# A change to a kernel

A Trainium2 kernel in raw Bass. Each change is traced through the code before it is run; then its result is given, and at the end why.

## The inputs

The reference program's inputs, by name, type and shape:

~~~text
x: float32 [16, 128, 128]
ctx_2048: float32 [16, 128, 256]
itok_Bx1_68_817: int32 [16, 1]
mask_BxS2_if0: int32 [16, 128]
mask_BxS2_fk1: float32 [16, 128]
g_xattn: float32 [4]
g_ffn: float32 [4]
L0_xattn_b: float32 [128]
L0_ffn_Wg: float32 [8, 128]
L0_ffn_bg: float32 [8]
L0_ffn_W1: float32 [8, 512, 128]
L0_ffn_b1: float32 [8, 512]
L0_ffn_W3: float32 [8, 512, 128]
L0_ffn_b3: float32 [8, 512]
L0_ffn_W2: float32 [8, 128, 512]
L0_ffn_b2: float32 [8, 128]
L1_xattn_W_in: float32 [128, 128]
L1_xattn_b_in: float32 [128]
L1_xattn_g_res: float32 [128]
L1_xattn_g_init: float32 [256]
L1_ffn_w1_w: float32 [512, 128]
L1_ffn_w1_s: float32 [512]
L1_ffn_w2_w: float32 [512, 128]
L1_ffn_w2_s: float32 [512]
L1_ffn_h1_w: float32 [512, 512]
L1_ffn_h1_s: float32 [512]
L1_ffn_h2_w: float32 [512, 512]
L1_ffn_h2_s: float32 [512]
L1_ffn_w3_w: float32 [128, 512]
L1_ffn_w3_s: float32 [128]
L2_xattn_W_src: float32 [256, 256]
L2_xattn_b_src: float32 [256]
L2_xattn_W_tgt: float32 [128, 128]
L2_xattn_b_tgt: float32 [128]
L2_xattn_W_out: float32 [128, 256]
L2_xattn_b_out: float32 [128]
L2_ffn_Wg: float32 [128, 8]
L2_ffn_bg: float32 [8]
L2_ffn_W1: float32 [8, 128, 512]
L2_ffn_b1: float32 [8, 512]
L2_ffn_W2: float32 [8, 512, 128]
L2_ffn_b2: float32 [8, 128]
L2_ffn_gamma: float32 [128]
L2_ffn_beta: float32 [128]
L3_xattn_w_qkv: float32 [384, 128]
L3_xattn_w_proj: float32 [128, 128]
L3_xattn_b_proj: float32 [128]
L3_ffn_router_w: float32 [128, 8]
L3_ffn_router_b: float32 [8]
L3_ffn_we_gate: float32 [8, 128, 128]
L3_ffn_we_up: float32 [8, 128, 128]
L3_ffn_we_down: float32 [8, 128, 128]
~~~

## The kernel

This version passes the check below. Parts that the changes do not touch are left out, as marked.

~~~python
from contextlib import ExitStack
import numpy as np
import concourse.bass as bass
from concourse import mybir
F32 = mybir.dt.float32
F32R = mybir.dt.float32r
I32 = mybir.dt.int32
U32 = mybir.dt.uint32
ALU = mybir.AluOpType
ACT = mybir.ActivationFunctionType
AX = mybir.AxisListType
NBAT = 16
# ... lines 13 to 17 left out
WS_COLS = [("Wg0", 32), ("Wg2", 32), ("Wr3", 32), ("Win", 128), ("Wsrc", 512), ("Wtgt", 128),
           ("Wout", 256), ("Wqkv", 384), ("Wproj", 128)]
VC_COLS = [("b1", 32), ("b3", 32), ("b2", 8), ("w1s", 4), ("w2s", 4), ("h1s", 4), ("h2s", 4), ("w3s", 1),
# ... lines 21 to 23 left out
CP_COLS = [("ident", 128), ("tri", 128), ("dec", 128), ("iota", 128), ("ones", 128), ("iop", 1),
# ... lines 25 to 39 left out
        self.sem = ctx.enter_context(nc.semaphore("s_" + name))
# ... lines 41 to 45 left out
        self.sem = ctx.enter_context(nc.semaphore("s_" + name))
# ... lines 47 to 52 left out
class Names:
# ... lines 54 to 62 left out
    def done(self, name, n):
        s = self(name)
        s.base += n
        if name not in self.OWN:
            self.free.append(self.made.pop(name))
def heads4(ap):
    return ap.rearrange("p (g k) -> p g k", g=4)
class Kernel:
    def __init__(self, nc, ctx, A, out):
        self.nc, self.ctx, self.A, self.out = nc, ctx, A, out
        self.sig = Names(nc, ctx)
# ... lines 74 to 100 left out
        self.ident = self.cp("ident")
# ... lines 102 to 117 left out
    def wt(self, n, a=0, b=None):
        s, e = WSP[n]
        return self.WS[:, s + a:(s + b if b is not None else e)]
# ... lines 121 to 133 left out
    def unused(self, bank, n):
        for _ in range(n):
            self.nc.tensor.transpose(self.PS[bank][:, 0:128], self.ident, self.ident)
    def turn4(self, pe, T, src):
        for G in range(4):
            i = pe.transpose(T[:, 128 * G:128 * G + 128], src[:, 128 * G:128 * G + 128], self.ident)
# ... lines 140 to 150 left out
        nc, A, sig = self.nc, self.A, self.sig
# ... lines 152 to 198 left out
class Heads:
    beside = False
    def __init__(self, K, st, tag, HD, NB, NV, extra=0):
        self.K, self.HD, self.NB, self.NV = K, HD, NB, NV
# ... lines 203 to 215 left out
        self.ON = sb(st, f"ON{tag}", [128, 2, 160])
# ... lines 217 to 222 left out
        K = self.K
# ... lines 224 to 226 left out
        pool, K, HD, po = self.K.nc.gpsimd, self.K, self.HD, self.K.po
# ... lines 228 to 232 left out
    def act_values(self):
        act, K, HD, n = self.K.nc.scalar, self.K, self.HD, self.NV * self.WO // 128
# ... lines 235 to 239 left out
        act.copy(v[:, :, HD:HD + 1], ones[:, 0:4 * n].unsqueeze(2)).then_inc(K.sig("sums_made").sem, 1)
    def counts(self):
        n, f = NBAT, NBAT * self.P
        return {"qc": 1, "sums_made": 1, "s1": f, "m1": f, "nm_turned": n, "nmt": n, "s2": f, "ee": f, "pv": n, "ot": n, "o_turned": n,
                "on": n, "part": self.parted} | {f"q{i}": 16 * 4 for i in range(4)} | {f"qm{i}": 16 * 4 for i in range(4)}
# ... lines 245 to 267 left out
    def sp_largest(self, b):
        sp, sig = self.K.nc.sync, self.K.sig
        sp.wait_ge(*sig("nmt")(b + 1))
        row = self.QT[31:128:32, b % 4, :]
        sp.dma_start(row.rearrange("u (g q) -> u g q", g=self.NG), self.NMT[:, b % 2, :]).then_inc(sig(f"qm{b % 4}").sem, 16)
    def queries_in(self, b):
        return self.K.sig(f"q{b % 4}")(16 * (b // 4 + 1))
# ... lines 275 to 280 left out
    def turn(self, T, src, n):
        pe = self.K.nc.tensor
        for g in range(n):
            ins = pe.transpose(T[:, 128 * g:128 * g + 128], src[:, 128 * g:128 * g + 128], self.K.ident)
        return ins
    def pe_largest(self, b, T):
        pe, sig = self.K.nc.tensor, self.K.sig
        pe.wait_ge(*sig("m1")(self.fills(b + 1)))
        return pe.transpose(T[0:self.NH, :], self.NM[:, b % 4, :], self.K.ident)
    def pe_scores(self, p, b1, moving, b3, keys):
        pe, sig, K = self.K.nc.tensor, self.K.sig, self.K
        do1, do3 = 0 <= b1 < NBAT, 0 <= b3 < NBAT
        n1, n3 = self.fills(b1) + p, self.fills(b3) + p
        if do1:
            if p == 0:
                pe.wait_ge(*self.queries_in(b1))
# ... lines 297 to 336 left out
        pe, sig, NB = self.K.nc.tensor, self.K.sig, self.NB
# ... lines 338 to 347 left out
        pe, sig = self.K.nc.tensor, self.K.sig
        pe.wait_ge(*sig("ot")(b + 1))
        self.turn(T, self.OT[:, b % 2, 0:self.WO], self.NH // 4).then_inc(sig("o_turned").sem, 1)
    def act_largest(self, b, T):
        act, sig = self.K.nc.scalar, self.K.sig
        act.wait_ge(*sig("nm_turned")(b + 1))
        if b >= 2:
            act.wait_ge(*self.largest_in(b - 2))
        return act.copy(self.NMT[:, b % 2, :], T[0:self.NH, :])
    def act_exp(self, b, p):
        act, sig = self.K.nc.scalar, self.K.sig
# ... lines 359 to 363 left out
    def act_gather(self, b):
        act, sig = self.K.nc.scalar, self.K.sig
# ... lines 366 to 368 left out
        act.copy(self.OT[:, b % 2, 0:self.WO], self.K.PS[4][:, 0:self.WO]).then_inc(sig("ot").sem, 1)
    def dve_max(self, b, p):
        dve, sig, src = self.K.nc.vector, self.K.sig, self.K.SA[:, :]
        nm = self.NM[:, b % 4, :]
        if p == 0 and b >= 4:
            dve.wait_ge(*sig("nm_turned")(b - 3))
# ... lines 375 to 384 left out
    def dve_out(self, b, T):
        dve, sig, dv, NH, HD = self.K.nc.vector, self.K.sig, self.K.dv, self.NH, self.HD
        o3 = self.rows(T[:, 0:self.WO])
        on = self.ON[:, b % 2, :]
        rc = on[:, 128:128 + NH].unsqueeze(2)
# ... lines 390 to 392 left out
        dve.tensor_tensor(on[:, 0:128].rearrange("p (h d) -> p h d", d=HD), o3[:, :, 0:HD],
                          rc.to_broadcast([128, NH, HD]), ALU.mult).then_inc(sig("on").sem, 1)
    def pe_keys_in(self, b):
        raise NotImplementedError
class Heads0(Heads):
    def pe_keys_in(self, b):
        pe, sig = self.K.nc.tensor, self.K.sig
        pe.wait_ge(*sig(f"keys_in{b // 4}")(16))
# ... lines 401 to 404 left out
class Heads2(Heads):
    def pe_keys_in(self, b):
        pe, sig = self.K.nc.tensor, self.K.sig
        pe.wait_ge(*sig(f"keys_in{b % 4}")(16 * (b // 4 + 1)))
        if b == 0:
            pe.wait_ge(*sig("key_masks")(16 * 4))
class Heads3(Heads):
    beside = True
    def pe_keys_in(self, b):
        pe, sig = self.K.nc.tensor, self.K.sig
        pe.wait_ge(*sig(f"keys_in{b % 4}")(16 * (b // 4 + 1)))
        if b % 4 == 0:
            pe.wait_ge(*sig(f"context_in{b // 4}")(16))
class Attn0:
    LAST = NBAT + 3
    def __init__(self, K, st, early):
        self.K, self.early = K, early
# ... lines 422 to 430 left out
        self.H = Heads0(K, st, "0", 8, 1, 4)
# ... lines 432 to 434 left out
        K = self.K
# ... lines 436 to 438 left out
    def counts(self):
        n = NBAT
        return self.H.counts() | {"stats": n, "xn1": n, "x_turned": n, "qcc": n, "vv": n, "x_done": n,
                                  "key_masks": 16 * 16} | {f"kx{i}": 1 for i in range(2)} | \
            {"bm": 1, "itok": 16, "b0": 16} | {f"{n}{i}": 16 for n in ("x", "ctx") for i in range(1, 4)} | \
            {f"dep{n}": 4 for n in ("", "_eq", "_count", "_cb", "_sc", "_mix", "_mt", "_uu", "_sum", "_ms", "_rs")} | {f"keys_in{i}": 16 for i in range(4)}
# ... lines 445 to 447 left out
    def sp_keys(self, g):
        K, sig, sp = self.K, self.K.sig, self.K.nc.sync
# ... lines 450 to 454 left out
        sp.dma_start(self.KT[0:128:4, c:c + 4, :], K.A["keys"][:, 4 * g:4 * g + 4, :]).then_inc(sig(f"keys_in{g}").sem, 16)
    def sp_masks(self, b0, b1):
        K, sig, sp = self.K, self.K.sig, self.K.nc.sync
# ... lines 458 to 461 left out
    def sp(self):
        K, H, sig, sp = self.K, self.H, self.K.sig, self.K.nc.sync
# ... lines 464 to 469 left out
        for s in range(0, self.LAST + 1):
            b2 = s - 2
# ... lines 472 to 494 left out
            if 0 <= b2 < NBAT:
                H.sp_largest(b2)
# ... lines 497 to 499 left out
    def pe(self):
        K, H, sig, pe = self.K, self.H, self.K.sig, self.K.nc.tensor
        A, B, C = (K.PS[i][:, :] for i in (5, 6, 7))
        read_a, read_b, read_c = [], [], [sig("bidx")(1)]
        for s in range(0, self.LAST + 1):
            b1, b2, b3, b4 = s - 1, s - 2, s - 3, s - 4
# ... lines 506 to 508 left out
            if s < NBAT:
                for r in read_a:
                    pe.wait_ge(*r)
                pe.wait_ge(*sig("xn1")(s + 1))
                pe.transpose(A[:, 0:128], self.XN[:, s % 2, :], K.ident).then_inc(sig("x_turned").sem, 1)
                read_a = [sig("qcc")(s + 1)]
            if 0 <= b2 < NBAT:
                for r in read_c:
                    pe.wait_ge(*r)
                H.pe_largest(b2, C[:, 0:128]).then_inc(sig("nm_turned").sem, 1)
                read_c = [sig("nmt")(b2 + 1)]
# ... lines 520 to 525 left out
            if 0 <= b4 < NBAT:
                for r in read_a:
                    pe.wait_ge(*r)
                H.pe_out(b4, A)
                read_a = [sig("on")(b4 + 1)]
            g, part = self.stage(s - 1)
            if 0 <= g < NGRP:
                for r in read_c:
                    pe.wait_ge(*r)
                if part == 0:
                    pe.wait_ge(*sig("dep_eq")(g + 1))
                    pe.matmul(C, K.cp("ones"), self.EQ[:, :], start=True, stop=True).then_inc(sig("dep_count").sem, 1)
                    read_c = [sig("dep_cb")(g + 1)]
                elif part == 1:
                    pe.wait_ge(*sig("dep_sc")(g + 1))
                    pe.matmul(C, K.cp("dec"), self.SC[:, :], start=True, stop=True).then_inc(sig("dep_mix").sem, 1)
                    read_c = [sig("dep_mt")(g + 1)]
                else:
                    pe.wait_ge(*sig("dep_mt")(g + 1))
                    pe.wait_ge(*sig("dep_uu")(g + 1))
                    for i in range(4):
                        c = slice(128 * i, 128 * i + 128)
                        ins = pe.matmul(C[:, c], self.MT[:, c], self.UU[:, c], start=True, stop=True)
                    ins.then_inc(sig("dep_sum").sem, 1)
                    read_c = [sig("dep")(g + 1)]
            read_b = self.early.pe(s, read_b)
    def act(self):
        K, H, sig, act = self.K, self.H, self.K.sig, self.K.nc.scalar
        A, C = K.PS[5][:, :], K.PS[7][:, :]
        for s in range(0, self.LAST + 1):
            b2, b3, b4 = s - 2, s - 3, s - 4
            if 0 <= b3 < NBAT:
                H.act_exp(b3, 0)
            if s < NBAT:
                act.wait_ge(*sig("x_turned")(s + 1))
                if s >= 2:
                    act.wait_ge(*H.queries_in(s - 2))
                act.copy(self.QC[:, s % 2, :], A[:, 0:128]).then_inc(sig("qcc").sem, 1)
# ... lines 564 to 566 left out
            if 0 <= b2 < NBAT:
                H.act_largest(b2, C[:, 0:128]).then_inc(sig("nmt").sem, 1)
# ... lines 569 to 573 left out
            if 0 <= g < NGRP and part == 1:
# ... lines 575 to 577 left out
                act.copy(self.MT[:, :], C).then_inc(sig("dep_mt").sem, 1)
            self.early.act(s)
    def dve_masks(self):
        K, sig, dve, dv = self.K, self.K.sig, self.K.nc.vector, self.K.dv
# ... lines 582 to 589 left out
    def dve(self):
        K, H, sig, dve, dv = self.K, self.H, self.K.sig, self.K.nc.vector, self.K.dv
        A, B, C = (K.PS[i][:, :] for i in (5, 6, 7))
# ... lines 593 to 599 left out
        for s in range(0, self.LAST + 1):
# ... lines 601 to 612 left out
            if 0 <= g < NGRP:
                self.dve_depool_read(g, part, C)
            if 0 <= b4 < NBAT:
# ... lines 616 to 618 left out
                dve.wait_ge(*sig("on")(b4 + 1))
                dve.scalar_tensor_tensor(out=K.X[:, b4, :], in0=H.ON[:, b4 % 2, 0:128], scalar=K.TG[:, 0:1],
# ... lines 621 to 632 left out
        K, sig, dve, dv, SQ = self.K, self.K.sig, self.K.nc.vector, self.K.dv, self.K.SQ
# ... lines 634 to 640 left out
        K, sig, pool, po = self.K, self.K.sig, self.K.nc.gpsimd, self.K.po
# ... lines 642 to 658 left out
        K, sig, dve, dv = self.K, self.K.sig, self.K.nc.vector, self.K.dv
# ... lines 660 to 673 left out
        K, sig, dve, dv = self.K, self.K.sig, self.K.nc.vector, self.K.dv
# ... lines 675 to 688 left out
        K, sig, dve = self.K, self.K.sig, self.K.nc.vector
# ... lines 690 to 697 left out
        K, sig, dve, dv = self.K, self.K.sig, self.K.nc.vector, self.K.dv
# ... lines 699 to 720 left out
        K, sig, pool = self.K, self.K.sig, self.K.nc.gpsimd
# ... lines 722 to 727 left out
        K, H, sig, pool = self.K, self.H, self.K.sig, self.K.nc.gpsimd
# ... lines 729 to 751 left out
class Features:
    def __init__(self, K, XB, banks):
        self.K, self.XB, self.banks = K, XB, banks
    def dve_normal(self, g, n, slot):
        K = self.K
# ... lines 757 to 760 left out
        K, pe = self.K, self.K.nc.tensor
        pe.wait_ge(*K.sig("xn")(n))
        K.turn4(pe, T, self.XB[g]).then_inc(K.sig("xn_turned").sem, 1)
    def act_hi(self, n, g, T):
        K, act = self.K, self.K.nc.scalar
        act.wait_ge(*K.sig("xn_turned")(n))
        act.copy(K.XTh[:, 512 * g:512 * g + 512], T).then_inc(K.sig("xt_hi").sem, 1)
    def dve_lo(self, n, g, T):
        K, dve, c = self.K, self.K.nc.vector, slice(512 * g, 512 * g + 512)
        dve.wait_ge(*K.sig("xt_hi")(n))
        dve.tensor_tensor(K.XTl[:, c], T, K.XTh[:, c].bitcast(F32), ALU.subtract).then_inc(K.sig("xt_lo").sem, 1)
class Early:
    def __init__(self, K, st, tag, raw0, src, WN, parts, behind, bank):
        self.K, self.raw0, self.src, self.WN, self.parts = K, raw0, src, WN, parts
# ... lines 775 to 786 left out
        K, dve, dv, st = self.K, self.K.nc.vector, self.K.dv, self.K.ST[:, 5 + g, :]
# ... lines 788 to 794 left out
        K, pool, po = self.K, self.K.nc.gpsimd, self.K.po
# ... lines 796 to 804 left out
        K, act = self.K, self.K.nc.scalar
# ... lines 806 to 811 left out
        K, pe = self.K, self.K.nc.tensor
        pe.wait_ge(*K.sig("xn")(g + 1))
        K.turn4(pe, T, self.XNB[:, g, :]).then_inc(K.sig("xn_turned").sem, 1)
    def act_hi(self, g, T):
        K, act = self.K, self.K.nc.scalar
        act.wait_ge(*K.sig("xn_turned")(g + 1))
        act.copy(K.XTh[:, 512 * g:512 * g + 512], T).then_inc(K.sig("xt_hi").sem, 1)
    def dve_lo(self, g, T):
        K, dve, c = self.K, self.K.nc.vector, slice(512 * g, 512 * g + 512)
# ... lines 821 to 834 left out
        K, dve = self.K, self.K.nc.vector
# ... lines 836 to 848 left out
        K, pool = self.K, self.K.nc.gpsimd
# ... lines 850 to 856 left out
class Router:
    TILES = 23
    def __init__(self, K, st, tag, raw0, wname, bname, gate, tgcol, behind, bank, chunks):
        self.K, self.tag, self.raw0, self.gate, self.tgcol, self.behind = K, tag, raw0, gate, tgcol, behind
# ... lines 861 to 897 left out
    def act_hi(self, c):
        K, act = self.K, self.K.nc.scalar
# ... lines 900 to 902 left out
        act.copy(hi, src).then_inc(K.sig("w_hi").sem, 1)
    def lo(self, eng, c):
        K = self.K
# ... lines 906 to 909 left out
        K, sp, sig = self.K, self.K.nc.sync, self.K.sig
# ... lines 911 to 917 left out
        K, sp, sig = self.K, self.K.nc.sync, self.K.sig
# ... lines 919 to 942 left out
        K, pe, sig = self.K, self.K.nc.tensor, self.K.sig
# ... lines 944 to 948 left out
    def pe_logits(self, g, freed):
        K, pe, sig = self.K, self.K.nc.tensor, self.K.sig
# ... lines 951 to 955 left out
        for i in range(4):
            ins = pe.matmul(self.T[:, 8 * i:8 * i + 8], self.XT[:, 128 * i:128 * i + 128], K.wt(self.wname)[:, 0:8],
# ... lines 958 to 961 left out
        K, pe, sig = self.K, self.K.nc.tensor, self.K.sig
# ... lines 963 to 972 left out
        K, pe, sig, n = self.K, self.K.nc.tensor, self.K.sig, 2 * h + j + 1
# ... lines 974 to 984 left out
        K, pe, sig, T, sel = self.K, self.K.nc.tensor, self.K.sig, self.T, self.SEL[0:64, h, 0:self.TILES]
# ... lines 986 to 1003 left out
        K, act, sig = self.K, self.K.nc.scalar, self.K.sig
# ... lines 1005 to 1012 left out
    def act_turned(self, g):
        K, act, sig = self.K, self.K.nc.scalar, self.K.sig
# ... lines 1015 to 1017 left out
        act.copy(self.XT[:, :], self.T).then_inc(sig("r_xt").sem, 1)
# ... lines 1019 to 1024 left out
        K, sig, dve = self.K, self.K.sig, self.K.nc.vector
# ... lines 1026 to 1029 left out
        sig, dve, op = self.K.sig, self.K.nc.vector, self.dve_small
# ... lines 1031 to 1046 left out
        sig, dve, op, rm, b = self.K.sig, self.K.nc.vector, self.dve_small, self.RM, slice(8 * h, 8 * h + 8)
# ... lines 1048 to 1058 left out
        K, sig, dve, op = self.K, self.K.sig, self.K.nc.vector, self.dve_small
# ... lines 1060 to 1071 left out
        K, sig, dve, op = self.K, self.K.sig, self.K.nc.vector, self.dve_small
# ... lines 1073 to 1088 left out
        K, sig, dve, n = self.K, self.K.sig, self.K.nc.vector, 2 * h + j
# ... lines 1090 to 1097 left out
        K, sig, dve, n = self.K, self.K.sig, self.K.nc.vector, 2 * h + j + 1
# ... lines 1099 to 1110 left out
        K, sig, dve, T, n = self.K, self.K.sig, self.K.nc.vector, self.T, self.TILES
# ... lines 1112 to 1117 left out
        K, dve, sig, dv = self.K, self.K.nc.vector, self.K.sig, self.K.dv
# ... lines 1119 to 1149 left out
        K, pool, sig = self.K, self.K.nc.gpsimd, self.K.sig
# ... lines 1151 to 1157 left out
        K, pool, po, sig = self.K, self.K.nc.gpsimd, self.K.po, self.K.sig
# ... lines 1159 to 1178 left out
        K, pool, sig = self.K, self.K.nc.gpsimd, self.K.sig
# ... lines 1180 to 1182 left out
        K, pool, sig, n = self.K, self.K.nc.gpsimd, self.K.sig, 2 * h + j
# ... lines 1184 to 1196 left out
        K = self.K
# ... lines 1198 to 1208 left out
        K = self.K
# ... lines 1210 to 1219 left out
class Experts:
    def __init__(self, K, st, early, tag, wname, bname, gate, chunks, NW, NC):
        self.K, self.early_part, self.tag, self.raw0, self.src, self.WN = K, early, tag, early.raw0, early.src, early.WN
# ... lines 1223 to 1250 left out
        K, sp, sig = self.K, self.K.nc.sync, self.K.sig
# ... lines 1252 to 1277 left out
        K = self.K
# ... lines 1279 to 1285 left out
        K, dve = self.K, self.K.nc.vector
# ... lines 1287 to 1292 left out
        K, pe = self.K, self.K.nc.tensor
# ... lines 1294 to 1298 left out
    def act_logits(self, g, T):
        K, act = self.K, self.K.nc.scalar
        act.wait_ge(*K.sig("logits")(g + 1))
        act.copy(self.LT[32 * g:32 * g + 32, :], T[0:32, :]).then_inc(K.sig("lt").sem, 1)
    def pe_logits_turn(self, T):
        K, pe = self.K, self.K.nc.tensor
# ... lines 1305 to 1309 left out
        K, sig, dve, dv = self.K, self.K.sig, self.K.nc.vector, self.K.dv
# ... lines 1311 to 1364 left out
        K, pool = self.K, self.K.nc.gpsimd
        pool.wait_ge(*K.sig("w_diff")(1))
        pool.tensor_tensor(self.RM[:, 4, :], K.EXPB[:, :], self.RM[:, 3, :], ALU.pow).then_inc(K.sig("w_pow").sem, 1)
    def pe_weights(self, T):
        K, pe = self.K, self.K.nc.tensor
        pe.wait_ge(*K.sig("cw")(1))
        pe.transpose(T[:, 0:128], self.O1[:, :], K.ident).then_inc(K.sig("c_turned").sem, 1)
    def act_weights(self, T):
        K, act = self.K, self.K.nc.scalar
        act.wait_ge(*K.sig("c_turned")(1))
        act.copy(self.CTT[:, :], T[:, 0:128]).then_inc(K.sig("ctt").sem, 1)
# ... lines 1376 to 1382 left out
        K, sig, dve = self.K, self.K.sig, self.K.nc.vector
# ... lines 1384 to 1388 left out
class Routed:
# ... lines 1390 to 1392 left out
        self.K, self.R, tag = K, router, router.tag
# ... lines 1394 to 1495 left out
    def pe_turn(self, t):
# ... lines 1497 to 1500 left out
        pe.transpose(K.PS[7][:, 0:128], self.XG[:, t % 4, :], K.ident).then_inc(sig("xt_done").sem, 1)
    def act_hi(self, t):
# ... lines 1503 to 1506 left out
        act.copy(self.XH[:, t % 2, :], K.PS[7][:, 0:128]).then_inc(sig("xh").sem, 1)
# ... lines 1508 to 1592 left out
    def dve(self):
# ... lines 1594 to 1596 left out
        for i in range(self.NT + 3):
            if 0 <= i - 2 < self.NT:
                self.dve_units(i - 2)
            if 0 <= i - 3:
                self.dve_result(i - 3)
# ... lines 1602 to 1645 left out
    def dve_result(self, t):
        K, dve, sig = self.K, self.K.nc.vector, self.K.sig
        dve.wait_ge(*sig("second")(t + 1))
        if t >= 3:
            dve.wait_ge(*self.stored(t - 3))
        dve.tensor_copy(self.Y[:, t % 3, :], self.ybank(t)[:, 0:128]).then_inc(*K.dv.up())
        dve.wait_ge(*K.dv.now())
        dve.tensor_tensor(self.Y[:, t % 3, :], self.ybank(t)[:, 128:256], self.Y[:, t % 3, :], ALU.add).then_inc(sig("y").sem, 1)
class Routed0(Routed):
# ... lines 1655 to 1720 left out
    def act_more(self, a, b):
        K, act, sig = self.K, self.K.nc.scalar, self.K.sig
        for c in range(a, b):
# ... lines 1724 to 1728 left out
            act.copy(hi, src).then_inc(sig("w2_hi").sem, 1)
# ... lines 1730 to 1789 left out
class Routed2(Routed):
# ... lines 1791 to 1818 left out
    def act_units(self, t):
# ... lines 1820 to 1823 left out
        act.copy(self.SH[:, t % 2, :], K.PS[4 + t % 2][:, :]).then_inc(sig("sh").sem, 1)
# ... lines 1825 to 1841 left out
class Experts3(Experts):
# ... lines 1843 to 1926 left out
    def act(self):
# ... lines 1928 to 1943 left out
        for g in range(NGRP):
            act.wait_ge(*sig("second")(N - 3 + g))
            act.copy(self.acc(g), self.ybank(g)).then_inc(sig("fin").sem, 1)
# ... lines 1947 to 2013 left out
class Lead:
# ... lines 2015 to 2057 left out
    def act_hi(self, n):
# ... lines 2059 to 2062 left out
        act.copy(self.XH, self.T).then_inc(K.sig("l_hi").sem, 1)
# ... lines 2064 to 2083 left out
class Mlp:
# ... lines 2085 to 2195 left out
    def act_w1(self, n0, n1):
        K, sig, act = self.K, self.K.sig, self.K.nc.scalar
        for n in range(n0, n1):
# ... lines 2199 to 2201 left out
            act.copy(self.W1H[:, 352 * n:352 * n + 352], K.raw(self.raw0 + k)[:, m:m + 352]).then_inc(sig("w1_hi").sem, 1)
# ... lines 2203 to 2322 left out
class Projected:
# ... lines 2324 to 2330 left out
    def dve_result(self, b, T, col):
        K, sig, dve = self.K, self.K.sig, self.K.nc.vector
        dve.wait_ge(*sig("outp")(b + 1))
        dve.wait_ge(*sig("x_biased")(b + 1))
        dve.scalar_tensor_tensor(out=K.X[:, b, :], in0=T, scalar=K.TG[:, col:col + 1],
                                 in1=K.X[:, b, :], op0=ALU.mult, op1=ALU.add).then_inc(sig("x_done").sem, 1)
class Attn2(Projected):
    LAST = NBAT + 4
    BIAS = "bout"
    def __init__(self, K, st, early):
# ... lines 2341 to 2351 left out
        self.KQ = sb(st, "KQ4", [128, 2, 2, 128])
# ... lines 2353 to 2357 left out
        pool.tensor_scalar(K.wt("Wtgt"), K.wt("Wtgt"), 0.25, 1.0, ALU.mult, ALU.mult)
        pool.tensor_scalar(self.BQ[:, :], K.vc("bq"), 0.25, 1.0, ALU.mult, ALU.mult).then_inc(sig("quarter").sem, 1)
    def counts(self):
        n = NBAT
        return self.H.counts() | {"stats": n, "vv": n, "xn1": n, "x_biased": n, "x_turned": n, "ft": n, "kq": n, "kqc": n,
                                  "quarter": 1, "kx": 1, "neg": 1, "key_masks": 64,
                                  "proj": n, "tv": n, "outp": n, "x_done": n, "pv": n + 1,
                                  "ot": n + 1, "fk": 32} | {f"keys_in{i}": 16 * 4 for i in range(4)}
    def sp(self):
# ... lines 2367 to 2373 left out
        for s in range(0, self.LAST + 1):
            b1 = s - 1
            if s < NBAT:
                sp.wait_ge(*sig("kqc")(s + 1))
# ... lines 2378 to 2381 left out
                H.sp_rows(self.KT[0:128:2, s, :], self.KQ[:, s % 2, 0, :], sig(f"keys_in{s % 4}").sem)
                H.sp_queries(s, self.KQ[:, s % 2, 1, :])
# ... lines 2384 to 2386 left out
    def pe(self):
        K, H, sig, pe = self.K, self.H, self.K.sig, self.K.nc.tensor
        A, B, C, O = (K.PS[i][:, :] for i in (5, 6, 7, 4))
        ws, wo = K.wt("Wsrc"), K.wt("Wout")
        read_a, read_b, read_c, read_o = [], [sig("quarter")(1)], [], []
        self.pe_turns(0)
        read_a = [sig("ft")(1)]
        for s in range(0, self.LAST + 1):
            b1, b3, b4, b5 = (s - i for i in (1, 3, 4, 5))
# ... lines 2396 to 2398 left out
            if s < NBAT:
# ... lines 2400 to 2402 left out
                for i in range(2):
                    pe.matmul(B[:, 0:128], ws[:, 256 * i:256 * i + 128], fc[:, 128 * i:128 * i + 128], start=(i == 0), stop=(i == 1))
                pe.matmul(B[:, 128:256], K.wt("Wtgt"), f, start=True, stop=True).then_inc(sig("kq").sem, 1)
                read_b = [sig("kqc")(s + 1)]
            H.pe_scores(0, b1, moving, b3, keys)
            if 0 <= b4:
                for r in read_o:
                    pe.wait_ge(*r)
                if 0 <= b5:
                    pe.wait_ge(*sig("on")(b5 + 1))
                    ins = pe.transpose(O[:, 256:384], H.ON[:, b5 % 2, 0:128], K.ident)
# ... lines 2414 to 2418 left out
            if s + 1 < NBAT:
                for r in read_a:
                    pe.wait_ge(*r)
                self.pe_turns(s + 1)
                read_a = [sig("ft")(s + 2)]
            for r in read_c:
                pe.wait_ge(*r)
            read_c = []
            if s < NBAT:
                for i in range(2):
                    ins = pe.matmul(C[:, 0:128], fc[:, 128 * i:128 * i + 128], ws[:, 256 * i + 128:256 * i + 256],
                                    start=(i == 0), stop=(i == 1))
                ins.then_inc(sig("proj").sem, 1)
                read_c.append(sig("tv")(s + 1))
            if 0 <= b5:
                pe.wait_ge(*sig("ot")(b4 + 1))
                pe.matmul(C[:, 128:256], self.FT[:, b5 % 7, :], wo[:, 0:128], start=True, stop=False)
                pe.matmul(C[:, 128:256], H.OT[:, b4 % 2, 256:384], wo[:, 128:256], start=False,
                          stop=True).then_inc(sig("outp").sem, 1)
                read_c.append(sig("x_done")(b5 + 1))
            if 0 <= b4 < NBAT:
                pe.wait_ge(*sig("ot")(b4 + 1))
                H.pe_out(b4, C[:, 256:512])
                read_c.append(sig("on")(b4 + 1))
            if 0 <= b1 < NBAT:
                for r in read_a:
                    pe.wait_ge(*r)
                H.pe_largest(b1, A[:, 384:512]).then_inc(sig("nm_turned").sem, 1)
                read_a = [sig("nmt")(b1 + 1)]
            read_b = self.early.pe(s, read_b)
    def pe_turns(self, s):
# ... lines 2450 to 2452 left out
        for i in range(2):
            pe.transpose(A[:, 128 * i:128 * i + 128], K.CTX[:, s, 128 * i:128 * i + 128], K.ident)
        pe.wait_ge(*sig("xn1")(s + 1))
        pe.transpose(A[:, 256:384], self.XN[:, s % 2, :], K.ident).then_inc(sig("x_turned").sem, 1)
    def act(self):
        K, H, sig, act = self.K, self.H, self.K.sig, self.K.nc.scalar
        A, O = K.PS[5][:, :], K.PS[4][:, :]
        self.act_features(0)
        for s in range(0, self.LAST + 1):
            b1, b3, b4, b5 = (s - i for i in (1, 3, 4, 5))
            if 0 <= b4:
                c = slice(0 if b4 < NBAT else 256, 384 if 0 <= b5 else 256)
# ... lines 2465 to 2467 left out
                if b5 >= 2:
                    act.wait_ge(*sig("outp")(b5 - 1))
                act.copy(H.OT[:, b4 % 2, c], O[:, c]).then_inc(sig("ot").sem, 1)
# ... lines 2471 to 2474 left out
            if 0 <= b1 < NBAT:
                H.act_largest(b1, A[:, 384:512]).then_inc(sig("nmt").sem, 1)
            self.early.act(s)
    def act_features(self, s):
        K, sig, act, A = self.K, self.K.sig, self.K.nc.scalar, self.K.PS[5][:, :]
        act.wait_ge(*sig("x_turned")(s + 1))
        if s >= 7:
            act.wait_ge(*sig("outp")(s - 6))
        if s >= 2:
            act.wait_ge(*sig("proj")(s - 1))
        act.copy(self.FC[:, s % 2, :], A[:, 0:256])
        act.copy(self.FT[:, s % 7, :], A[:, 256:384]).then_inc(sig("ft").sem, 1)
    def dve_rows(self, b, T):
        K, sig, dve = self.K, self.K.sig, self.K.nc.vector
        dve.wait_ge(*sig("kq")(b + 1))
        if b == 0:
            dve.wait_ge(*sig("fk")(32))
        if b >= 2:
            dve.wait_ge(*sig(f"keys_in{(b - 2) % 4}")(16 * ((b - 2) // 4 + 1)))
            dve.wait_ge(*self.H.queries_in(b - 2))
        dve.scalar_tensor_tensor(out=self.KQ[:, b % 2, 0, :], in0=T[:, 0:128], scalar=K.vc("bk"), in1=self.FK[:, b, :],
                                 op0=ALU.add, op1=ALU.mult)
        dve.scalar_tensor_tensor(out=self.KQ[:, b % 2, 1, :], in0=T[:, 128:256], scalar=self.BQ[:, :], in1=self.FK[:, b, :],
                                 op0=ALU.add, op1=ALU.mult).then_inc(sig("kqc").sem, 1)
    def dve(self):
        K, H, sig, dve, dv = self.K, self.H, self.K.sig, self.K.nc.vector, self.K.dv
        B, C = K.PS[6][:, :], K.PS[7][:, :]
# ... lines 2502 to 2506 left out
        for s in range(0, self.LAST + 1):
            b1, b4, b5 = s - 1, s - 4, s - 5
            if s < NBAT:
                self.dve_rows(s, B)
# ... lines 2511 to 2516 left out
            elif 0 <= b5:
                dve.wait_ge(*sig("outp")(b5 + 1))
            if s < NBAT:
                dve.wait_ge(*sig("proj")(s + 1))
                if s >= 2:
                    dve.wait_ge(*sig("vv")(s - 1))
                dve.tensor_tensor(self.TV[:, s % 2, :], C[:, 0:128], K.br("bsrc")[:, 128:256], ALU.add).then_inc(sig("tv").sem, 1)
            if 0 <= b4 < NBAT:
                H.dve_out(b4, C[:, 256:512])
            if 0 <= b5:
                self.dve_result(b5, C[:, 128:256], 2)
# ... lines 2528 to 2543 left out
class Attn3(Projected):
    LAST = NBAT + 4
    BIAS = "bproj"
    def __init__(self, K, st, early):
# ... lines 2548 to 2551 left out
        self.UT = sb(st, "UT6", [128, 2, 128])
        self.KQ = sb(st, "KQ6", [128, 2, 256])
# ... lines 2554 to 2572 left out
        pool.wait_ge(*sig("e_stats")(b + 1))
        pool.tensor_scalar(rs, K.ST[:, slot, 1:2], 1.0, LN_EPS, ALU.mult, ALU.add).then_inc(*po.up())
        pool.wait_ge(*po.now())
        pool.tensor_tensor(rs, rs, K.HALF[:, 0:1], ALU.pow).then_inc(sig("e_rsqrt").sem, 1)
    def dve_mixed(self, b):
        K, sig, dve, dv, slot = self.K, self.K.sig, self.K.nc.vector, self.K.dv, (4, 8)[b % 2]
        r = K.DEP[:, b, :]
        dve.wait_ge(*sig("e_rsqrt")(b + 1))
        dve.scalar_tensor_tensor(out=r, in0=r, scalar=K.ST[:, slot, 0:1], in1=K.GB[:, 0, :], op0=ALU.subtract,
                                 op1=ALU.mult).then_inc(*dv.up())
        dve.wait_ge(*dv.now())
        dve.scalar_tensor_tensor(out=K.X[:, b, :], in0=r, scalar=K.RS[:, slot, 0:1], in1=K.X[:, b, :], op0=ALU.mult,
                                 op1=ALU.add).then_inc(*dv.up())
        dve.wait_ge(*dv.now())
        K.dve_stats(b % 4, [K.X[:, b, :]])
    def keys_constant(self, eng, g):
        K = self.K
        self.H.constant_rows(eng, self.KT[:, 4 * g:4 * g + 4, :].rearrange("p b k -> p (b k)"), 16, K.cp("kx")).then_inc(K.sig(f"kx{g}").sem, 1)
    def sp_keys(self, g):
        K, sig, sp = self.K, self.K.sig, self.K.nc.sync
        sp.wait_ge(*sig(f"kx{g}")(1))
        sp.dma_start(self.KT[0:128:4, 4 * g:4 * g + 4, :], K.A["keys"][:, 4 * g:4 * g + 4, :]).then_inc(sig(f"context_in{g}").sem, 16)
    def counts(self):
        n = NBAT
        return self.H.counts() | self.sums.counts() | {"e_stats": n, "e_rsqrt": n, "scaled_q": 1, "stats": n, "vv": n, "vself": n, "xn1": n, "x_biased": n, "x_turned": n,
                                  "u_turned": n, "ft": n, "ut": n, "kq": n, "kqc": n, "proj": n, "outp": n,
                                  "x_done": n} | {f"keys_in{i}": 16 * 4 for i in range(4)} | {f"kx{i}": 1 for i in range(5)} | {f"context_in{i}": 16 for i in range(4)}
    def sp(self):
        K, H, sig, sp = self.K, self.H, self.K.sig, self.K.nc.sync
        self.sp_keys(0)
        for s in range(0, self.LAST + 1):
            b2 = s - 2
            if s == 4:
                self.early.sp()
            if 1 <= s < 4:
                self.sp_keys(s)
            if s < NBAT:
                sp.wait_ge(*sig("kqc")(s + 1))
                if s == 0:
                    sp.wait_ge(*sig("kx4")(1))
                if s >= 4:
                    sp.wait_ge(*sig("s2")(H.fills(s - 3)))
                elif s == 0:
                    sp.wait_ge(*sig("qc")(1))
                H.sp_rows(self.KT[0:128:4, NBAT + s % 4, :], self.KQ[:, s % 2, 128:256], sig(f"keys_in{s % 4}").sem)
                H.sp_queries(s, self.KQ[:, s % 2, 0:128])
            if 0 <= b2 < NBAT:
                H.sp_largest(b2)
    def pe(self):
        K, H, sig, pe = self.K, self.H, self.K.sig, self.K.nc.tensor
        A, B, C = (K.PS[i][:, :] for i in (5, 6, 7))
        read_a, read_b, read_c = [], [sig("scaled_q")(1)], []
        unused = lambda n: K.unused(4, n)
        unused(80)
        for s in range(0, self.LAST + 1):
            b1, b2, b3, b4, b5 = (s - i for i in range(1, 6))
            own1, own3 = NBAT + b1 % 4, NBAT + b3 % 4
            moving = lambda r, c: self.KT[r, b1 % NBAT:own1 + 1:own1 - b1 % NBAT, c:c + 128]
            keys = lambda kb, r, c: self.KT[r, own3 if kb else b3 % NBAT, c:c + 128]
            slots = [b4 % 4, 4 + b4 % 4]
            def scores(j):
                H.pe_scores(j, b1, moving, b3, keys)
            def values(h):
                if 0 <= b4 < NBAT:
                    if h == 0:
                        pe.wait_ge(*sig("vv")(b4 + 1))
                        pe.wait_ge(*sig("vself")(b4 + 1))
                        if b4 >= 1:
                            pe.wait_ge(*sig("ot")(b4))
                    ins = H.pe_values(b4, slots, h, h + 4)
                    if h == 12:
                        ins.then_inc(sig("pv").sem, 1)
            if s < NBAT:
                for r in read_a:
                    pe.wait_ge(*r)
                pe.wait_ge(*sig("xn1")(s + 1))
                pe.transpose(A[:, 0:128], self.XN[:, s % 2, :], K.ident).then_inc(sig("x_turned").sem, 1)
                read_a = [sig("ft")(s + 1)]
            if s < 3:
                unused(8)
# ... lines 2653 to 2668 stand in the diff
            if 0 < s < 3:
                unused(4)
            if s < NBAT:
                f = self.FT[:, s % 2, :]
                pe.wait_ge(*sig("ft")(s + 1))
                for r in read_b:
                    pe.wait_ge(*r)
                for g in range(2):
# ... lines 2677 to 2690 stand in the diff
                read_c = []
# ... lines 2692 to 2698 stand in the diff
                H.pe_out(b4, B)
                read_b = [sig("on")(b4 + 1)]
    def act(self):
        K, H, sig, act = self.K, self.H, self.K.sig, self.K.nc.scalar
        A, B, C = (K.PS[i][:, :] for i in (5, 6, 7))
        H.act_values()
        for s in range(0, self.LAST + 1):
            b2, b3, b4, b5 = (s - i for i in range(2, 6))
            def exps(*js):
                if 0 <= b3 < NBAT:
                    for j in js:
                        H.act_exp(b3, j)
            if s < NBAT:
                act.wait_ge(*sig("x_turned")(s + 1))
# ... lines 2713 to 2734 stand in the diff
            exps(3)
            self.early.act(s)
    def dve(self):
        K, H, sig, dve, dv = self.K, self.H, self.K.sig, self.K.nc.vector, self.K.dv
        A, B, C = (K.PS[i][:, :] for i in (5, 6, 7))
        self.keys_constant(dve, 4)
        self.keys_constant(dve, 0)
        H.constant_rows(dve, H.QT[:, :, :].rearrange("p i w -> p (i w)"), 16, 0.0).then_inc(sig("qc").sem, 1)
        for b in range(3):
            self.dve_shift(b)
        self.dve_sum(0)
        self.dve_sum(1)
        self.dve_mixed(0)
        self.dve_sum(2)
        self.dve_mixed(1)
        for s in range(0, self.LAST + 1):
            b1, b4, b5 = s - 1, s - 4, s - 5
            def largest(j):
                if 0 <= b1 < NBAT:
                    H.dve_max(b1, j)
            largest(0)
            if s + 2 < NBAT:
                self.dve_mixed(s + 2)
            largest(1)
            if s + 3 < NBAT:
                self.dve_sum(s + 3)
            largest(2)
            if s < NBAT:
                dve.wait_ge(*sig("proj")(s + 1))
                if s == 0:
                    dve.wait_ge(*sig("sums_made")(1))
                if s >= 4:
# ... lines 2767 to 2777 stand in the diff
                H.dve_out(b4, B)
            if s < 3:
                self.keys_constant(dve, 1 + s)
            self.early.dve(s)
    def pool(self):
        K, H, sig, pool = self.K, self.H, self.K.sig, self.K.nc.gpsimd
        pool.tensor_scalar(K.wt("Wqkv", 0, 128), K.wt("Wqkv", 0, 128), 8.0 ** -0.5, 1.0, ALU.mult, ALU.mult).then_inc(
            sig("scaled_q").sem, 1)
        self.pool_root(0)
        self.pool_root(1)
        self.pool_xn(0)
        self.pool_root(2)
        self.pool_xn(1)
        pool.wait_ge(*sig("sums_made")(1))
        for s in range(0, self.LAST + 1):
            if 8 <= s + 4 < NBAT:
                self.sums.pool(s + 4)
            if s + 3 < NBAT:
                self.pool_root(s + 3)
            if s + 2 < NBAT:
                self.pool_xn(s + 2)
            if s < NBAT:
                if s >= 4:
                    pool.wait_ge(*sig("pv")(s - 3))
                H.pool_values(s % 4, K.CTX[:, s, 128:256], 1.0).then_inc(sig("vv").sem, 1)
            self.early.pool(s)
def programs(P):
    P.sp()
    P.pool()
    P.act()
    P.pe()
    P.dve()
def first_two(K):
    with ExitStack() as both:
        router = Router0(K, both, "0", 0, "Wg0", "bg0", True, 4, 4, 6, 16)
        with ExitStack() as st:
            P = Attn0(K, st, router)
            programs(P)
            K.end_phase(P.counts())
        with ExitStack() as st:
            P = Routed0(K, st, router)
            programs(P)
            K.end_phase(P.counts())
def third_two(K):
    with ExitStack() as both:
        router = Router2(K, both, "2", 19, "Wg2", "bg2", False, None, 5, 6, 16)
        with ExitStack() as st:
            P = Attn2(K, st, router)
            programs(P)
            K.end_phase(P.counts())
        with ExitStack() as st:
            P = Routed2(K, st, router)
            programs(P)
            K.end_phase(P.counts())
def last_two(K):
    with ExitStack() as both:
        K.features(both, "3")
        early = Early(K, both, "3", 27, K.A["w3"], 256, 2, 5, 5)
        with ExitStack() as st:
            P = Attn3(K, st, early)
            programs(P)
            K.end_phase(P.counts())
        with ExitStack() as st:
            P = Experts3(K, st, early)
            programs(P)
            P.sp_out()
def flamingo_kernel(nc, A, out):
    with ExitStack() as ctx:
        K = Kernel(nc, ctx, A, out)
        K.setup()
        with ExitStack() as lead:
            K.lead = Lead(K, lead)
            first_two(K)
            with ExitStack() as st:
                P = Mlp(K, st, 11)
                programs(P)
                K.end_phase(P.counts())
        third_two(K)
        last_two(K)
def constants():
# ... lines 2858 to 2864 left out
    cols = {"ident": np.eye(128, dtype=f), "tri": (i[:, None] <= i[None, :]).astype(f), "dec": dec,
# ... lines 2866 to 2874 left out
def kernel(**inputs):
# ... lines 2876 to 2888 left out
    ws = {
# ... lines 2890 to 2892 left out
        "Wqkv": np.concatenate([wqkv[:, p8], wqkv[:, 128 + p8], wqkv[:, 256:384]], axis=1),
        "Wproj": a["L3_xattn_w_proj"].T,
    }
    vcs = {
        "b1": a["L0_ffn_b1"].reshape(32, 128).T, "b3": a["L0_ffn_b3"].reshape(32, 128).T, "b2": a["L0_ffn_b2"].T,
# ... lines 2898 to 2942 left out
~~~

## The check

Each version is built for the chip and then run in the instruction-level simulator with its race detector on. The run must end, and the outputs must be finite and agree with the reference within bounds. A version can fail by a data race, a semaphore race, a deadlock, NaN or inf, wrong values, a read of memory that it has not written, or a refusal by the build. The simulator fills memory that was never written with NaN and refuses most reads of bytes that still belong to an earlier tile.

## Change 1, to the kernel above

~~~diff
--- before.py
+++ after.py
@@ -2653,16 +2653,6 @@
             scores(0)
             if 0 < s < 4:
                 unused(4)
-            for r in read_c:
-                pe.wait_ge(*r)
-            read_c = []
-            if 0 <= b2 < NBAT:
-                H.pe_largest(b2, C[:, 0:128]).then_inc(sig("nm_turned").sem, 1)
-                read_c.append(sig("nmt")(b2 + 1))
-            if 0 <= b5:
-                pe.wait_ge(*sig("on")(b5 + 1))
-                pe.transpose(C[:, 128:256], H.ON[:, b5 % 2, 0:128], K.ident).then_inc(sig("u_turned").sem, 1)
-                read_c.append(sig("ut")(b5 + 1))
             values(0)
             values(4)
             scores(1)
@@ -2677,14 +2667,24 @@
                     ins = pe.matmul(B[:, 128 * g:128 * g + 128], K.wt("Wqkv", 128 * g, 128 * g + 128), f, start=True, stop=True)
                 ins.then_inc(sig("kq").sem, 1)
                 read_b = [sig("kqc")(s + 1)]
-            values(8)
+                pe.matmul(A[:, 128:256], f, K.wt("Wqkv", 256, 384), start=True, stop=True).then_inc(sig("proj").sem, 1)
+                read_a = [sig("vself")(s + 1)]
+            for r in read_c:
+                pe.wait_ge(*r)
+            read_c = []
+            if 0 <= b2 < NBAT:
+                H.pe_largest(b2, C[:, 0:128]).then_inc(sig("nm_turned").sem, 1)
+                read_c.append(sig("nmt")(b2 + 1))
+            if 0 <= b5:
+                pe.wait_ge(*sig("on")(b5 + 1))
+                pe.transpose(C[:, 128:256], H.ON[:, b5 % 2, 0:128], K.ident).then_inc(sig("u_turned").sem, 1)
+                read_c.append(sig("ut")(b5 + 1))
             scores(2)
             if 0 < s < 4:
                 unused(4)
+            values(8)
             values(12)
-            if s < NBAT:
-                pe.matmul(A[:, 128:256], f, K.wt("Wqkv", 256, 384), start=True, stop=True).then_inc(sig("proj").sem, 1)
-                read_a = [sig("vself")(s + 1)]
+            scores(3)
             if 0 <= b5:
                 for r in read_c:
                     pe.wait_ge(*r)
@@ -2692,7 +2692,6 @@
                 pe.matmul(C[:, 256:384], self.UT[:, b5 % 2, :], K.wt("Wproj"), start=True, stop=True).then_inc(sig("outp").sem, 1)
                 read_c.append(sig("x_done")(b5 + 1))
             self.early.pe(s, read_a)
-            scores(3)
             if 0 <= b4 < NBAT:
                 for r in read_b:
                     pe.wait_ge(*r)
@@ -2713,22 +2712,20 @@
                 if s >= 2:
                     act.wait_ge(*sig("proj")(s - 1))
                 act.copy(self.FT[:, s % 2, :], A[:, 0:128]).then_inc(sig("ft").sem, 1)
-            exps(0)
-            if 0 <= b5:
-                act.wait_ge(*sig("u_turned")(b5 + 1))
-            if 0 <= b2 < NBAT:
-                H.act_largest(b2, C[:, 0:128]).then_inc(sig("nmt").sem, 1)
-            if 0 <= b5:
-                if b5 >= 2:
-                    act.wait_ge(*sig("outp")(b5 - 1))
-                act.copy(self.UT[:, b5 % 2, :], C[:, 128:256]).then_inc(sig("ut").sem, 1)
-            exps(1)
+            exps(0, 1)
             if s < NBAT:
                 act.wait_ge(*sig("kq")(s + 1))
                 if s >= 2:
                     act.wait_ge(*sig(f"keys_in{(s - 2) % 4}")(16 * ((s - 2) // 4 + 1)))
                     act.wait_ge(*H.queries_in(s - 2))
                 act.copy(self.KQ[:, s % 2, :], B[:, 0:256]).then_inc(sig("kqc").sem, 1)
+            if 0 <= b2 < NBAT:
+                H.act_largest(b2, C[:, 0:128]).then_inc(sig("nmt").sem, 1)
+            if 0 <= b5:
+                act.wait_ge(*sig("u_turned")(b5 + 1))
+                if b5 >= 2:
+                    act.wait_ge(*sig("outp")(b5 - 1))
+                act.copy(self.UT[:, b5 % 2, :], C[:, 128:256]).then_inc(sig("ut").sem, 1)
             exps(2)
             if 0 <= b4 < NBAT:
                 H.act_gather(b4)
@@ -2767,11 +2764,11 @@
                     dve.wait_ge(*sig("pv")(s - 3))
                 dve.tensor_copy(H.rows(H.VV[:, 4 + s % 4, :])[:, :, 0:8],
                                 A[:, 128:256].rearrange("p (h d) -> p h d", d=8)).then_inc(sig("vself").sem, 1)
-            if 0 <= b5:
-                self.dve_result(b5, C[:, 256:384], 3)
             if s + 3 < NBAT:
                 self.dve_shift(s + 3)
             largest(3)
+            if 0 <= b5:
+                self.dve_result(b5, C[:, 256:384], 3)
             if 0 <= b4 < NBAT:
                 if b4 >= 2:
                     dve.wait_ge(*sig("u_turned")(b4 - 1))
~~~

### Trace

1. The diff, hunk by hunk.
   - PE: the block that waits `read_c`, runs `H.pe_largest` into C[:, 0:128] and transposes ON into C[:, 128:256] moves from after `scores(0)` to after the `kq` matmuls.
   - PE: the `proj` matmul into A[:, 128:256] moves up beside `kq`. `values(8)` moves behind `scores(2)`. `scores(3)` moves ahead of the `outp` matmul.
   - ACT: `exps(0, 1)` run first, then the KQ copy, then `act_largest`, then the UT copy. The `u_turned` wait moves from before `act_largest` to after it.
   - DVE: `dve_result(b5, C[:, 256:384], 3)` moves behind `largest(3)`.
   - Banks: A=5, B=6, C=7. No new buffers or names.

2. Bank A. Is the earlier `proj` write ordered against the FT copy of A[:, 0:128]? PE does `pe.wait_ge(*sig("ft")(s + 1))` before the `kq` matmuls, so ACT's read has ended. The next transpose into A waits `read_a = [sig("vself")(s + 1)]`, and `self.early.pe(s, read_a)` is handed the same list. The body of `early.pe` is left out; its argument has the same value as before. `f` and `Wqkv` are the operands used before, now inside the same `if s < NBAT`.

3. Does the new order deadlock? Take s=8: b1=7, b2=6, b3=5, b4=4, b5=3.
   - PE: scores(0), values(0), values(4), scores(1), kq, proj, then the turns, scores(2), values(8), values(12), scores(3), outp, pe_out(4).
   - ACT: ft, exp 0 and 1 (fed by scores 0 and 1), kqc (kq), nmt (nm_turned), ut (u_turned), exp 2, gather, exp 3.
   - DVE: largest 0 to 2, vself (proj), largest(3), result (outp), out.
   - The turns wait for `m1` of batch 6 and `on` of batch 3, both from DVE step 7. `outp` waits `nmt` and `ut`, which ACT issues before exp 2.
   - No cycle shows among the printed waits. The inner waits of `act_exp` and `pe_scores` are left out.

4. SP at s=8 waits `kqc` and later `nmt` in `sp_largest`; ACT now produces them in that same order. ACT's KQ copy waits for queries of batch 6, which SP issued in step 6. First trips s=0 and s=1 skip the largest block on both engines. Last trip s=20: b4=16 is out and b5=15 still runs turn, UT, outp and result. The counts of `nm_turned`, `nmt`, `u_turned`, `ut`, `outp` and `x_done` do not change.

5. DVE's later `dve_result`: can PE rewrite bank C under it? PE appends `sig("x_done")(b5 + 1)` to `read_c`, and step s+1 waits that list before `pe_largest`. In the same step, `outp` is issued only after `nmt` and `ut`, so ACT's reads have ended. These hold.

6. Can ACT's read of C[:, 0:128] meet PE's write of C[:, 128:256]? First trip with both is s=5: b2=3, b5=0. PE runs `H.pe_largest(b2, C[:, 0:128]).then_inc(sig("nm_turned").sem, 1)`, reaching 4, then `pe.wait_ge(*sig("on")(b5 + 1))`, which is on ≥ 1 from DVE's step 4, then transposes into C[:, 128:256] and increments `u_turned` to 1. ACT's `act_largest` waits `nm_turned` ≥ 4, and `largest_in` of batch 1, then copies `T[0:self.NH, :]`. Neither wait involves `u_turned`.

7. Does anything else order that pair? ACT's earlier waits in the step are `x_turned`, the exp inputs from scores 0 and 1, `kq`, and DMA semaphores; all are met before PE's ON transpose. On PE, between the two transposes stands only the `on` wait, which comes from DVE and not from this copy; `nmt` is waited only later, before `outp`. So the copy and the transpose are unordered.

8. Do they conflict although the columns differ? The transpose writes all 128 partitions of bank 7 and the copy reads partitions 0 to NH-1 of bank 7, so quadrant 0 is shared. The Trainium skill's PSUM page says that a TensorE write and a ScalarE read in one bank and quadrant collide even at disjoint columns, and must be guarded by bank. The removed placement of `act.wait_ge(*sig("u_turned")(b5 + 1))` ahead of `act_largest` was that guard. The same opening recurs for s=5 to 17.

9. Weighing: steps 2 to 5 close or show no fault. Step 6 leaves an unordered PE write and ACT read in bank C, first at s=5, on every schedule as a missing order. Forecast: a data race by PSUM bank conflict.

Verdict before the run: it fails with a data race (chance of passing: 5 in 100).

### Result

The version failed with a data race.

~~~text
PsumBankConflict: PSUM bank conflict (core 0): Activation READ(bank7) and the earlier PE WRITE(bank7) both use PSUM bank 7, partitions 0-31, and nothing orders them: the earlier instruction is PE instruction #4358 and engine Activation is only synchronized with PE instructions through #4357.
Prior Instruction I-17357 :  PE Matmult wait:S[s_qcc]>=35 out=[dt.float32@bank7_set+128:[[512, 128], [1, 128]]] in=[dt.float32@CP_set:[[909, 128], [1, 128]], dt.float32@ON6_set:[[320, 128], [1, 128]]] start_tensor_calc=True stop_tensor_calc=True is_transpose=True tile_size=(128, 128) tile_position=(0, 0)  update:S[s_t_made]++1
Current Instruction I-16533 : ACT TensorCopy wait:S[s_q1]>=84 out=[dt.float32@NMT6_set+128:[[256, 16], [1, 128]]] in=[dt.float32@bank7_set:[[512, 16], [1, 128]]]  update:S[s_dep_cb]++1
~~~

## Trying a fix

Steps 6 to 8 found it. PE #4358 is the ON6 transpose to `bank7_set+128`, the Activation read is the NMT6 copy, and its PE knowledge stops at #4357, the `pe_largest` transpose. ACT needs `u_turned` before `act_largest`; moving the wait keeps the new order.

~~~diff
--- before.py
+++ after.py
@@ -2720,8 +2720,9 @@
                     act.wait_ge(*H.queries_in(s - 2))
                 act.copy(self.KQ[:, s % 2, :], B[:, 0:256]).then_inc(sig("kqc").sem, 1)
+            if 0 <= b5:
+                act.wait_ge(*sig("u_turned")(b5 + 1))
             if 0 <= b2 < NBAT:
                 H.act_largest(b2, C[:, 0:128]).then_inc(sig("nmt").sem, 1)
             if 0 <= b5:
-                act.wait_ge(*sig("u_turned")(b5 + 1))
                 if b5 >= 2:
                     act.wait_ge(*sig("outp")(b5 - 1))
~~~

With `u_turned` counted before the NMT copy, both PE writes to bank 7 have ended, and `outp` waits `nmt` and `ut`. The ON transpose needs only `on` and the previous `x_done`, both from DVE's previous step, so no cycle appears. No count changes. The remaining risk is a second fault in the left-out waits of `act_exp`, `pe_values` or `early`, around the moved `values(8)`; that risk looks small. Chance of passing: 90 in 100.

The patched version passed the check.

The run confirms that the moved wait cures the race in the simulator; the patched version was not run on a chip. Where both run, the NMT copy again waits for the ON transpose, and so for `on`, as it did before the change; the rest of the new order stays. The forecast's "needs only `on` and the previous `x_done`" is false: at s=5 `read_c` holds `nmt` from step 4, and `m1` stands before it too. Making PE wait for `nmt` before that transpose would order the pair too; that was not run.

## Why change 1 failed

The rule comes from the Trainium skill's PSUM page: a TensorE write and a ScalarE read of one bank and quadrant at once collide, even at disjoint columns. Before the change the `u_turned` wait ahead of `act_largest` kept them apart. A run on a chip could go wrong too: `PSUM_COLLISION` and wrong data when the two overlap.

The trace in hindsight. The forecast was right, and steps 6 to 8 decided it. Step 7's list of ACT's earlier waits is incomplete: it leaves out the printed `act.wait_ge(*sig("proj")(s - 1))` before the FT copy. PE meets that wait two steps earlier, so the conclusion stands. Step 2 rests on the left-out body of `early.pe`, step 3 on left-out waits in `act_exp` and `pe_scores`, step 7 on those in `act_exp`, step 6 on the left-out body of `largest_in`. The patched version, differing from the failing one only by the moved wait, passes; that settles for the simulator the doubts about deadlock, bank A and the later `dve_result`.

To carry over. When a wait moves past a PSUM access, check every other engine's access that the wait had ordered against it in the same bank and quadrant, because disjoint columns do not keep the accesses of two engines apart there.
